# A change to a kernel

A Trainium2 kernel in raw Bass. Each change is traced through the code before it is run; then its result is given, and at the end why.

## The inputs

From the reference program:

~~~python
kernel_name = 'mk_seq_postln_d1_jaxref_r8_b17c87'
_drawn_inputs = setup_inputs
def setup_inputs(seed: int=0):
    np.random.seed(seed)
    _w = jnp.asarray
    def _L0_attn_setup():
        import jax, jax.numpy as jnp
        import numpy as np
        B, N, D = (8, 128, 512)
        H = 8
        HEAD_DIM = D // H
        E = HEAD_DIM // H
        key = jax.random.key(seed)
        ks = jax.random.split(key, 7)
        s = 0.02
        return {'x': jax.random.normal(ks[0], (B, N, D), dtype=jnp.float32), 'Wqk_w': jax.random.normal(ks[1], (2 * HEAD_DIM, D), dtype=jnp.float32) * s, 'Wqk_b': jnp.zeros((2 * HEAD_DIM,), dtype=jnp.float32), 'Wv_w': jax.random.normal(ks[2], (HEAD_DIM, D), dtype=jnp.float32) * s, 'Wv_b': jnp.zeros((HEAD_DIM,), dtype=jnp.float32), 'Wo_w': jax.random.normal(ks[3], (D, HEAD_DIM), dtype=jnp.float32) * s, 'Wo_b': jnp.zeros((D,), dtype=jnp.float32)}
    _L0_attn_in = _L0_attn_setup()
    def _L0_ffn_setup():
        import jax, jax.numpy as jnp
        import numpy as np
        H = 512
        I = 1792
        G = 128
        def dequant(q, s, g=G):
            O, In = q.shape
            return (q.reshape(O, In // g, g).astype(s.dtype) * s[:, :, None]).reshape(O, In)
        key = jax.random.key(seed)
        ks = jax.random.split(key, 7)
        x = jax.random.normal(ks[0], (2, 256, H), dtype=jnp.float32)
        def mk_qlinear(kq, ksc, out_d, in_d):
            q = jax.random.randint(kq, (out_d, in_d), -8, 8, dtype=jnp.int32)
            s = jax.random.uniform(ksc, (out_d, in_d // G), dtype=jnp.float32, minval=0.005, maxval=0.02)
            return (q, s)
        gate_q, gate_s = mk_qlinear(ks[1], ks[2], I, H)
        up_q, up_s = mk_qlinear(ks[3], ks[4], I, H)
        down_q, down_s = mk_qlinear(ks[5], ks[6], H, I)
        return {'x': x, 'gate_q': gate_q, 'gate_s': gate_s, 'up_q': up_q, 'up_s': up_s, 'down_q': down_q, 'down_s': down_s}
    _L0_ffn_in = _L0_ffn_setup()
    _d = {'L0_attn_x': _L0_attn_in['x'], 'L0_attn_Wqk_w': _L0_attn_in['Wqk_w'], 'L0_attn_Wqk_b': _L0_attn_in['Wqk_b'], 'L0_attn_Wv_w': _L0_attn_in['Wv_w'], 'L0_attn_Wv_b': _L0_attn_in['Wv_b'], 'L0_attn_Wo_w': _L0_attn_in['Wo_w'], 'L0_attn_Wo_b': _L0_attn_in['Wo_b'], 'L0_ffn_gate_q': _L0_ffn_in['gate_q'], 'L0_ffn_gate_s': _L0_ffn_in['gate_s'], 'L0_ffn_up_q': _L0_ffn_in['up_q'], 'L0_ffn_up_s': _L0_ffn_in['up_s'], 'L0_ffn_down_q': _L0_ffn_in['down_q'], 'L0_ffn_down_s': _L0_ffn_in['down_s']}
    _x0 = _d['L0_attn_x']
    _d['L0_attn_x'] = jax.random.normal(jax.random.fold_in(jax.random.key(seed), 1), (2, 1024, 512), dtype=_x0.dtype)
    del _x0
    return _d
def setup_inputs(seed=0):
    import zlib
    import numpy as np
    out = dict(_drawn_inputs(seed))
    spreads = {'L0_attn_Wqk_b': (0.0, 0.8), 'L0_attn_Wv_b': (0.0, 0.8), 'L0_attn_Wo_b': (0.0, 0.1)}
    factors = {'L0_attn_Wqk_w': 8.0, 'L0_attn_Wv_w': 8.0, 'L0_attn_Wo_w': 8.0}
    for name, (base, spread) in spreads.items():
        noise = np.random.default_rng([zlib.crc32(name.encode()), seed]).standard_normal(out[name].shape)
        drawn = base * np.exp(spread * noise) if base else spread * noise
        out[name] = jnp.asarray(drawn.astype(out[name].dtype))
    for name, factor in factors.items():
        out[name] = (out[name] * factor).astype(out[name].dtype)
    return out
~~~

## The kernel

This version passes the check below. Parts that the changes do not touch are left out, as marked.

~~~python
from contextlib import ExitStack
import numpy as np
import concourse.bass as bass
from concourse import mybir
ALU = mybir.AluOpType
ACT = mybir.ActivationFunctionType
F32 = mybir.dt.float32
F16 = mybir.dt.float16
I32 = mybir.dt.int32
AX = mybir.AxisListType
P = 128
B, N, D = 2, 1024, 512
T = B * N
H, E = 8, 8
HD = H * E
I = 1792
C = D // P
G = I // P
TB = 512
NB = T // TB
BT = TB // P
KT = N // P
TH = H // 2
ROWS = P // 2
MROW = 4 * E
PARTS = 4 * (1 + N // TB)
VC = 32
HG = 4
NG = H // HG
STEPS = NG * KT
ALL = NB * STEPS
FG = HG * BT * 2
FIRST = NB * NG * FG
AHEAD = FG + 14
TILES = NB * G
LAG = 3
EARLY = 4
NM = 6
HELD = 4
LOW = 8
ROWS_D = G + 1
TINY = 2.0 ** -62
EPS = 1e-5
MINUS_ONES = float(np.array([0xBC00BC00], np.uint32).view(np.float32)[0])
def build(nc, x, xT, wqkT, bqk, wvT, bv, woT, bo, gq, gs, uq, us, dq, ds, ds_next, spread, out):
    ctx = ExitStack()
    with ctx:
        def sb(name, shape, dt):
            return ctx.enter_context(nc.sbuf_tensor(name, shape, dt))
        def sem(name):
            return ctx.enter_context(nc.semaphore(name))
# ... lines 52 to 86 left out
        SPAN = ROWS_D * D // P
        both = rows_low[:, 4, 0:2 * SPAN]
        own_s, next_s = [both[:, k * SPAN:(k + 1) * SPAN] for k in range(2)]
        tiny = rows_low[:, 5, 0:2 * SPAN]
        down_s = rows_low[:, 6, 0:SPAN]
        first_row = bo_s
        last_row, last_wd = [wob[:, k, :] for k in range(2)]
        scales = sb("scales", [P, 2 * G * C], F32)
        gs_s, us_s = [scales[:, k * G * C:(k + 1) * G * C].rearrange("p (g c) -> p g c", g=G) for k in range(2)]
        small = sb("small", [P, 2 * G * C], F32)
        ratio = sb("ratio", [P, 2 * G * C], F32)
        gr, ur = [ratio[:, k * G * C:(k + 1) * G * C].rearrange("p (g c) -> p g c", g=G) for k in range(2)]
        ident = sb("ident", [P, P], F32)
        mhalf = sb("mhalf", [P, BT], F32)
        warm = sb("warm", [P, 1], F32)
        still = sb("still", [P, TB], F16)
        avt = sb("avt", [P, 2, TB], F32)
        att = sb("att", [P, NB, BT, HD], F32)
        attT = sb("attT", [2 * HD, TB // 2], F32)
        rec = sb("rec", [P, BT, HG], F32)
        mxh = sb("mxh", [P, 2, HG * BT, 2], F32)
        mx = sb("mx", [P, 2, HG * BT], F32)
        mres = sb("mres", [P, HG * BT], F32)
        mp = sb("mp", [P, 2, 3 * HG * BT], F16)
        mrows = sb("mrows", [3 * HG * BT, 2, P], F16)
        ident16 = sb("ident16", [P, P], F16)
        st = sb("st", [P, BT, 6], F32)
        mv = sb("mv", [P, BT, 2], F32)
        veps = sb("veps", [P, BT], F32)
        rstd = sb("rstd", [P, BT], F32)
        ps = ctx.enter_context(nc.psum_tensor("ps", [P, 8, TB], F32))
        bank = [ps[:, k, :] for k in range(8)]
        AVB = 6
        VTB = (3, 2)
        gbank, ubank = (bank[4], bank[7]), (bank[5], bank[6])
        RING = (4, 5, 7)
        s_xt = [[sem(f"xt_loaded{k}_{c}") for c in range(C)] for k in range(2)]
        s_wqk = sem("qk_weights_loaded")
        s_bqk = sem("qk_bias_loaded")
# ... lines 126 to 148 left out
        s_topc = sem("row_maxima_combined")
        s_turned = sem("row_maxima_turned")
        s_row = sem("scale_row_steps")
        s_cast = sem("scales_spread")
        s_unit = sem("scales_in_place")
        s_scaled = sem("qk1_scaled")
        s_high = sem("qk_high_ready")
        s_low = sem("qk_low_ready")
        s_put = sem("rows_placed_in_psum")
        s_kept = sem("rows_kept_in_stack0")
        s_half = sem("second_half_q_rows_in_stack0")
        s_stk1 = [sem(f"rows_in_stack1_half{jj}") for jj in range(2)]
        s_rf = sem("ring_full")
        s_rr = sem("first_pass_reduced")
        s_m0 = sem("first_max_turn_read")
        s_of = sem("turn_full")
        s_read = sem("turn_read_by_act")
        s_aside = sem("turn_read_by_dve")
        s_norm = sem("attention_normalised")
        s_mxc = sem("maxima_combined")
        s_msp = sem("maxima_split")
        s_mrow = sem("max_parts_ready")
        s_mld = [sem(f"max_rows_in_stack{g}") for g in range(NG)]
        s_scf = sem("scores_full")
        s_exp = sem("exp_done")
        s_av = sem("av_step_done")
        s_ave = sem("av_evacuated")
        s_rec = sem("denominators_inverted")
        s_add = sem("attention_added")
        s_bn = sem("ln_stats_of_tile")
        s_st = sem("ln_mean_variance_ready")
        s_ve = sem("ln_variance_plus_eps")
        s_rstd = sem("ln_inverse_ready")
        s_x1 = sem("x1_ready")
        s_hi = sem("x1_high_ready")
        s_lo = sem("x1_low_ready")
        s_x1t = [sem(f"x1t_turned{u}") for u in range(NB)]
# ... lines 186 to 202 left out
        def firsts_at(n, pair):
            m = AHEAD + 4 * n + 2 * pair
            return range(m, min(m + 2, FIRST))
        def ring_uses_at(n, pair):
            uses = [("first", m) for m in firsts_at(n, pair)]
            if (n, pair) in TOPS_AT:
                uses.append((TOPS_AT[n, pair], 1))
            return uses
        TOPS_AT = {(2, 1): "tops", (4, 1): "cast"}
        before = [("first", n) for n in range(AHEAD)]
# ... lines 213 to 215 left out
        def ring_bank(*use):
            return bank[RING[ring_index[use] % 3]]
        def ring_count(*use):
            return ring_index[use] + 1
        def wait_ring_read(engine, kind, n):
            if kind == "first":
                engine.wait_ge(s_rr, n + 1)
            elif kind == "tops":
                engine.wait_ge(s_row, 6)
            elif kind == "cast":
                engine.wait_ge(s_unit, 6)
            else:
                engine.wait_ge(s_m0, 1)
        def turns_at(n, pair):
            if pair == 0:
                return []
            f, r = divmod(n + 3, KT)
            if r == 0 and f < NB * NG:
                return [("M", f, 0)]
            f, r = divmod(n - 9, KT)
            if r == 0 and 0 <= f < LASTF:
                return [("avT", f, 0)]
            r = n - STEPS
            if r == 2:
                return [("attT", 0, 0)]
            if r in WO_AT:
                return [("wo", 0, WO_AT.index(r))]
            return []
        WO_AT = (3, 4)
        LASTF = NB * NG - 2
        DRAIN = ALL - 11
        ASIDE = {DRAIN: ("attT", 1, 0), DRAIN + 1: ("wo", 1, 0), DRAIN + 3: ("wo", 1, 1), DRAIN + 4: ("avT", LASTF, 0),
# ... lines 248 to 251 left out
        def aside_bank(*use):
            return 4 if use[0] == "wo" else 7
        def before_in_bank(*use):
            return [other for other in aside[:aside.index(use)] if aside_bank(*other) == aside_bank(*use)][-1:]
        def aside_at(n, pair):
            return [ASIDE[n]] if pair and n in ASIDE else []
        tail = [("avT", NB * NG - 1, 0), ("attT", NB - 1, 0), ("wo", NB - 1, 0), ("wo", NB - 1, 1)]
        def in_shared_banks():
            order = []
            for n in range(ALL):
                for pair in range(2):
                    order += [("scores", n, pair)] + turns_at(n, pair)
            return order + tail
        shared = in_shared_banks()
        shared_index = {use: i for i, use in enumerate(shared)}
        all_turns = [use for n in range(ALL) for use in aside_at(n, 1) + turns_at(n, 1)] + tail
        turn_count = {use: i + 1 for i, use in enumerate(all_turns)}
        out_count = {use: i + 1 for i, use in enumerate(use for use in all_turns if use[0] != "avT" and use not in aside)}
        def wait_aside_read(engine, use):
            if use[0] == "avT":
                engine.wait_ge(s_norm, use[1] + 1)
            else:
                engine.wait_ge(s_aside, copy_count[use])
        def wait_attT(engine, u):
            if ("attT", u, 0) in copy_count:
                engine.wait_ge(s_aside, copy_count["attT", u, 0])
            else:
                engine.wait_ge(s_read, out_count["attT", u, 0])
        def shared_banks(*use):
            return 2 * ((shared_index[use] + 1) % 2)
        def wait_shared_read(engine, kind, n, k):
            if kind == "scores":
                engine.wait_ge(s_exp, 2 * n + k + 1)
            elif kind == "avT":
                engine.wait_ge(s_norm, n + 1)
            else:
                engine.wait_ge(s_read, out_count[kind, n, k])
        placed = [use for t in range(TH) for use in ((1, 0, t), (0, 0, t), (1, 1, t))]
        def put_bank(n):
            return bank[(0, 1, AVB)[n] if n < 3 else (AVB, 3)[(n - 3) % 2]]
        def half_slots(kind, part):
            return slice(part, part + 3, 2) if kind == 0 else slice(2 * part, 2 * part + 2)
        def place_rows(engine, jj):
            for kind in range(2):
                for part in range(2):
                    for slot in range(4)[half_slots(kind, part)]:
                        r, at = ROWS * jj + E * slot, kind * HD + jj * HD // 2
                        src = (high, low)[part][at:at + HD // 2, :]
                        if kind:
                            engine.dma_start(ks[1][r:r + E, :, :], src).then_inc(s_stk1[jj], 16)
                            continue
                        for k in range(N // TB):
                            engine.dma_start(qs[1][r:r + E, k, :, :], src[:, k * TB:(k + 1) * TB])\
                                .then_inc(s_stk1[jj], 16)
        def first_unit(n):
            u, r = divmod(n, H * BT * 2)
            g, r = divmod(r, FG)
            tt, r = divmod(r, BT * 4)
            qt, r = divmod(r, 4)
            half, jj = divmod(r, 2)
            return u, g, tt, qt, half, jj
# ... lines 313 to 326 left out
        PERIODS = max(p for p in slots if any(slots[p])) + 1
        LAST_ORDER = (0, 1, 2, 3)
        STATS_AT = {1: 5, 2: 12, 3: 19}
        RESULT_AT = (26, 34, 48)
        RESIDUAL_AT = 28
        LAST_ROW_AT = 49
        LAST_BLOCK = (NB - 1) * G
        residuals = [(k, j) for k in range(BT) for j in range(k + 1)]
        def residual_count(k, j):
            return residuals.index((k, j)) + 1
        def scaled_count(t, k):
            return t + 1 + (t >= LAST_BLOCK + k)
        def down_row(i):
            return rows_low[:, i, :] if i < LOW else rows_high[:, i - LOW, :]
        @block.sync
        def _(sp):
            def load_xt(b):
                for k in range(2):
                    if b == 0 and k == 0:
                        sp.dma_start(wqk_s[:], wqkT).then_inc(s_wqk, 16)
                    for c in range(C):
                        q0 = (2 * b + k) * TB
                        sp.dma_start(xt[k][:, c, :], xT[c, :, q0:q0 + TB]).then_inc(s_xt[k][c], 16)
                    if b == 0 and k == 0:
                        sp.dma_start(bqk_s[:], bqk).then_inc(s_bqk, 16)
# ... lines 352 to 357 left out
            def place_second_half():
                for jj in range(2):
                    for part in range(2):
                        for slot in range(4)[half_slots(0, part)]:
                            r = ROWS * jj + E * slot
                            src = (high, low)[part][jj * HD // 2:(jj + 1) * HD // 2, TB:2 * TB]
                            sp.dma_start(qs[0][r:r + E, 1, :, :], src).then_inc(s_half, 16)
            def max_rows(f):
                u, g = divmod(f, NG)
# ... lines 367 to 396 left out
            def turn_x1(u):
                for t in range(BT):
                    sp.wait_ge(s_lo, BT * u + t + 1)
                    if u >= 2 and t == 0:
                        sp.wait_ge(s_av, 2 * (u - 1) * 2 * STEPS)
                    sp.dma_start_transpose(x1t[u][:, t, :, :], split[:, t, :, :].rearrange("p s d -> p (s d)"))\
                        .then_inc(s_x1t[u], 16)
# ... lines 404 to 413 left out
            sp.wait_ge(s_xb, 2)
            sp.dma_start(first_row.unsqueeze(1), spread[0:1, :].partition_broadcast(P)).then_inc(s_first, 16)
            sp.dma_start(rows_low[:, 0:LOW, :], spread[1:LOW + 1, :].partition_broadcast(P)).then_inc(s_rows[0], 16)
            sp.wait_ge(s_av, 2 * ALL)
# ... lines 418 to 430 left out
        def _(pool):
# ... lines 432 to 441 left out
            for kind in range(2):
                for part in range(2):
                    for t in range(TH):
                        own = pick[:, kind, part, t, :].rearrange("p (j s e) -> p j s e", j=2, e=E)
                        src = ident[:, kind * HD:(kind + 1) * HD].rearrange("p (j e t) -> p j e t", j=2, t=TH)
                        nc.gpsimd.tensor_copy(own[:, :, half_slots(kind, part), :],
                                              src[:, :, :, t].unsqueeze(2).to_broadcast([P, 2, 2, E])).then_inc(s_pick, 1)
            pool.wait_ge(s_pick, 18)
            nc.gpsimd.tensor_copy(ident16[:], ident[:]).then_inc(s_id, 1)
# ... lines 451 to 462 left out
            def inverse(n, tiles=slice(0, BT), stats=0):
                pool.wait_ge(s_st, stats or n + 1)
                nc.gpsimd.tensor_scalar(veps[:, tiles], mv[:, tiles, 1], EPS, None, ALU.add).then_inc(s_ve, 1)
                pool.wait_ge(s_ve, n + 1)
                nc.gpsimd.tensor_tensor(rstd[:, tiles], veps[:, tiles], mhalf[:, tiles], ALU.pow).then_inc(s_rstd, 1)
            def split_max(f):
                part = [mp[:, f % 2, :].rearrange("p (j i q) -> p i j q", j=2, i=3)[:, i, :, :] for i in range(3)]
                top = mx[:, f % 2, :].rearrange("p (j q) -> p j q", j=2)
                rest = mres[:].rearrange("p (j q) -> p j q", j=2)
                pool.wait_ge(s_mxc, f + 1)
                nc.gpsimd.tensor_copy(part[0], top).then_inc(s_msp, 1)
                pool.wait_ge(s_msp, 3 * f + 1)
                nc.gpsimd.tensor_tensor(rest, top, part[0], ALU.subtract).then_inc(s_msp, 1)
                pool.wait_ge(s_msp, 3 * f + 2)
                nc.gpsimd.tensor_copy(part[1], rest).then_inc(s_msp, 1)
                pool.wait_ge(s_msp, 3 * f + 3)
                nc.gpsimd.tensor_tensor(part[2], rest, part[1], ALU.subtract).then_inc(s_mrow, 1)
            pool.wait_ge(s_fill, 6)
            def second_batch_parts():
                pool.wait_ge(s_unit, 6)
                pool.wait_ge(s_put, len(placed))
                pool.wait_ge(s_half, 16 * 8)
                nc.gpsimd.tensor_scalar(qkf, qkf, unit[:, 1:2], None, ALU.mult).then_inc(s_scaled, 1)
                pool.wait_ge(s_scaled, 1)
                nc.gpsimd.tensor_copy(high, qkf).then_inc(s_high, 1)
                pool.wait_ge(s_high, 3)
                nc.gpsimd.tensor_tensor(low, qkf, high, ALU.subtract).then_inc(s_low, 1)
            def load_weights(f):
                pool.wait_ge(s_mld[f % NG], 16 * 2 * (f // NG + 1))
                if f == 2:
                    for c in range(C):
# ... lines 494 to 506 left out
            def x1_parts(u, t):
                n = BT * u + t
                pool.wait_ge(s_x1, n + 1)
                if u and t == 0:
                    pool.wait_ge(s_x1t[u - 1], 16 * BT)
                nc.gpsimd.tensor_copy(split[:, t, 0, :], x1[:, n, :]).then_inc(s_hi, 1)
                pool.wait_ge(s_hi, n + 1)
                nc.gpsimd.tensor_tensor(split[:, t, 1, :], x1[:, n, :], split[:, t, 0, :], ALU.subtract)\
                  .then_inc(s_lo, 1)
            def apply(blk, t):
                x1_t = x1[:, blk * BT + t, :]
                nc.gpsimd.tensor_scalar(x1_t, x1_t, mv[:, t, 0:1], rstd[:, t:t + 1], ALU.subtract, ALU.mult)\
                  .then_inc(s_res, 1)
            def add_attention(u, t):
                n = BT * u + t
                pool.wait_ge(s_xb, u * TB // N + 1)
                pool.wait_ge(s_read, out_count["wo", u, t // 2])
                nc.gpsimd.tensor_tensor(x1[:, n, :], wob[:, t, :], x1[:, n, :], ALU.add).then_inc(s_add, 1)
            def add_bias(b):
                pool.wait_ge(s_bo, 16)
                pool.wait_ge(s_x[b], 16)
                half = x1[:, b * N // P:(b + 1) * N // P, :]
                nc.gpsimd.tensor_tensor(half, half, bo_s.unsqueeze(1).to_broadcast([P, N // P, D]), ALU.add)\
                  .then_inc(s_xb, 1)
            for f in range(2, NB * NG):
                split_max(f)
                if f == 2:
                    add_bias(0)
                if f in (2, 3, 4):
                    load_weights(f)
                if f == 6:
                    add_bias(1)
                if f == 3:
                    for t in range(BT):
                        add_attention(0, t)
            inverse(0)
            for t in range(BT):
                x1_parts(0, t)
            def add_result(blk, k):
                n = BT * blk + k
                pool.wait_ge(s_dr[k], G * (blk + 1))
                nc.gpsimd.tensor_tensor(x1[:, n, :], wob[:, k, :], x1[:, n, :], ALU.add).then_inc(s_tr, 1)
            def inner_parts(t):
                pool.wait_ge(s_us[t % 2], C * (t // 2 + 1))
                if t >= NM:
                    pool.wait_ge(s_df[BT - 1], t - NM + 1)
                nc.gpsimd.tensor_copy(mparts[:, 0, t % NM, :], sg[t % 2]).then_inc(s_mh, 1)
                pool.wait_ge(s_mh, t + 1)
                nc.gpsimd.tensor_tensor(mparts[:, 1, t % NM, :], sg[t % 2], mparts[:, 0, t % NM, :], ALU.subtract)\
                  .then_inc(s_ml, 1)
            def scale_residual(k, j):
                if k == 0:
                    pool.wait_ge(s_first, 16)
                    pool.wait_ge(s_rows[0], 16)
                if j:
                    pool.wait_ge(s_resid, residual_count(k, j) - 1)
                x1_t = x1[:, BT * (NB - 1) + k, :]
                nc.gpsimd.tensor_tensor(x1_t, x1_t, down_row(j - 1) if j else first_row, ALU.mult).then_inc(s_resid, 1)
            def last_tile():
                pool.wait_ge(s_rows[1], 16)
                pool.wait_ge(s_dq, 32)
                nc.gpsimd.tensor_tensor(last_row, down_row(G - 2), down_row(G - 1), ALU.mult).then_inc(s_lastw, 1)
                nc.gpsimd.tensor_tensor(last_wd, wd[:, G - 1, :], down_row(G - 1), ALU.mult).then_inc(s_lastw, 1)
            for t in range(BT):
                add_attention(NB - 1, t)
# ... lines 572 to 595 left out
        def _(act):
            def project_qk(b, k):
                act.wait_ge(s_proj, (1, 2, 4, 6)[2 * b + k])
                if b and k == 0:
                    act.wait_ge(s_low, 2)
                nc.scalar.activation(qkf[:, k * TB:(k + 1) * TB], bank[k], ACT.Identity, bias=bqk_s[:])\
                  .then_inc(s_projr, 1)
            def project_v(b):
                act.wait_ge(s_proj, (3, 5)[b])
                if b:
                    act.wait_ge(s_vt, b)
                else:
                    act.wait_ge(s_wv, 32)
                nc.scalar.activation(vtmp, bank[2], ACT.Identity, bias=bv_s[:]).then_inc(s_projr, 1)
            def high_parts():
                act.wait_ge(s_unit, 3)
                for k in range(2):
                    cols = slice(k * TB, (k + 1) * TB)
                    nc.scalar.activation(high[:, cols], qkf[:, cols], ACT.Copy, scale=unit[:, 0:1]).then_inc(s_high, 1)
            def place_v(b):
                act.wait_ge(s_vt, b + 1)
                if b == 0:
                    act.wait_ge(s_zero, 1)
                for k in range(2):
                    src = bank[VTB[b]].rearrange("p (t k h e) -> p t k h e", t=BT, k=2, h=H)[:, :, k, :, :]
                    nc.scalar.activation(vst[b][:, k * BT:(k + 1) * BT, :, 0:E], src, ACT.Copy).then_inc(s_vc, 1)
            def keep(n):
                kind, k, t = placed[n]
                act.wait_ge(s_put, n + 1)
                if kind:
                    nc.scalar.activation(ks[0][:, t, k * TB:(k + 1) * TB], put_bank(n), ACT.Identity,
                                         bias=kbias[:]).then_inc(s_kept, 1)
                else:
                    nc.scalar.activation(qs[0][:, k, t, :], put_bank(n), ACT.Copy).then_inc(s_kept, 1)
            def exps(n, pair):
                pi, at = 2 * n + pair, shared_banks("scores", n, pair)
                act.wait_ge(s_scf, pi + 1)
                if n >= 2 and pair == 0:
                    act.wait_ge(s_av, 2 * (n - 1))
                nc.scalar.activation(pbuf[:, pi % 4, :].rearrange("p (a n) -> p a n", a=2), ps[:, at:at + 2, :], ACT.Exp,
                                     scale=gamma[:, n // (ALL // B):n // (ALL // B) + 1]).then_inc(s_exp, 1)
            def av_out(f):
                act.wait_ge(s_av, 2 * (f + 1) * KT)
                if f >= 2:
                    act.wait_ge(s_of, turn_count["avT", f - 2, 0])
                nc.scalar.activation(avt[:, f % 2, :], bank[AVB], ACT.Copy).then_inc(s_ave, 1)
            def first_max_out():
                act.wait_ge(s_rf, ring_count("M", 0))
                nc.scalar.activation(mrows[:, 0, :], ring_bank("M", 0)[0:3 * HG * BT, :].bitcast(F16)[:, 0:P],
                                     ACT.Copy).then_inc(s_m0, 1)
            def max_out(f):
                act.wait_ge(s_of, turn_count["M", f, 0])
                if f >= 2:
                    act.wait_ge(s_mld[f % NG], 16 * 2 * (f // NG))
                src = bank[shared_banks("M", f, 0)][0:3 * HG * BT, :].bitcast(F16)[:, 0:P]
                nc.scalar.activation(mrows[:, f % 2, :], src, ACT.Copy).then_inc(s_read, 1)
            def wo_out(u, k):
                act.wait_ge(s_of, turn_count["wo", u, k])
                if u:
                    act.wait_ge(s_add, 2 * k + 2)
                at = shared_banks("wo", u, k)
                nc.scalar.activation(wob[:, 2 * k:2 * k + 2, :], ps[:, at:at + 2, :], ACT.Copy).then_inc(s_read, 1)
            def att_out(u):
                act.wait_ge(s_of, turn_count["attT", u, 0])
                nc.scalar.activation(attT[:], bank[shared_banks("attT", u, 0)][:, 0:TB // 2], ACT.Copy).then_inc(s_read, 1)
            def turn_out(kind, u, k):
                if kind == "attT":
                    att_out(u)
                if kind == "wo":
                    wo_out(u, k)
                if kind == "M":
                    max_out(u)
            act.wait_ge(s_const, 1)
            nc.scalar.activation(warm[:], mhalf[:, 0:1], ACT.Identity)
            act.wait_ge(s_bqk, 16)
            for k in range(2):
                project_qk(0, k)
            high_parts()
            act.wait_ge(s_fill, 3)
            for n in range(3):
                keep(n)
            project_v(0)
            keep(3)
            place_v(0)
            for n in range(4, 9):
# ... lines 681 to 697 left out
            av_out(NB * NG - 1)
            act.wait_ge(s_ratio, 1)
            act.wait_ge(s_av, 2 * ALL)
            def scale_gate(t, c):
                act.wait_ge(s_gf[t % 2], C * (t // 2) + c + 1)
                nc.scalar.activation(gbank[t % 2], gbank[t % 2], ACT.Copy, scale=gr[:, t % G, c:c + 1])\
                  .then_inc(s_gs[t % 2], 1)
            def scale_up(t, c):
                act.wait_ge(s_uf[t % 2], C * (t // 2) + c + 1)
                nc.scalar.activation(ubank[t % 2], ubank[t % 2], ACT.Copy, scale=ur[:, t % G, c:c + 1])\
                  .then_inc(s_us[t % 2], 1)
            def silu(t):
                act.wait_ge(s_gf[t % 2], C * (t // 2 + 1))
                if t >= 2:
                    act.wait_ge(s_ml, t - 1)
                nc.scalar.activation(sg[t % 2], gbank[t % 2], ACT.Silu, scale=gs_s[:, t % G, C - 1:C])\
                  .then_inc(s_gs[t % 2], 1)
            def slot(p, k):
                for what, *args in slots[p][k]:
                    if what == "tail":
                        turn_out(*args)
# ... lines 719 to 738 left out
        def _(pe):
            def projections(b):
                def qk(k, c):
                    pe.wait_ge(s_xt[k][c], 16 * (b + 1))
                    if b and c == 0:
                        pe.wait_ge(s_kept, k + 1)
                    mm = nc.tensor.matmul(bank[k], wqk_s[:, c, :], xt[k][:, c, :], start=(c == 0), stop=(c == C - 1))
                    if c == C - 1:
                        mm.then_inc(s_proj, 1)
                def v(c):
                    if b and c == 0:
                        pe.wait_ge(s_projr, 3)
                    if b:
                        pe.wait_ge(s_xt[1][c], 32)
                    for k in range(2):
                        mm = nc.tensor.matmul(bank[2][k * HD:(k + 1) * HD, :], wv_s[:, c, :], xt[k][:, c, :],
                                              start=(c == 0), stop=(c == C - 1))
                    if c == C - 1:
                        mm.then_inc(s_proj, 1)
                def vt():
                    pe.wait_ge(s_projr, (3, 5)[b])
                    if b == 0:
                        pe.wait_ge(s_unit, 3)
                    for t in range(BT):
                        mm = nc.tensor.transpose(bank[VTB[b]][:, t * P:(t + 1) * P], vtmp[:, t * P:(t + 1) * P], ident[:])
                    mm.then_inc(s_vt, 1)
# ... lines 765 to 767 left out
                return [(qk, k, c) for k in range(2) for c in range(C)] + [(v, 0), (v, 1), (turn_tops, 0, bank[3]), (v, 2),
                                                                           (cast_scales, 0, bank[3]), (v, 3), (vt,)]
            def turn_tops(b, dst):
                pe.wait_ge(s_topc, b + 1)
                if b == 0:
                    pe.wait_ge(s_id, 2)
                nc.tensor.transpose(dst[0:1, 0:P], tops[:, 2:3], ident[:]).then_inc(s_rf if b else s_turned, 1)
            def cast_scales(b, dst):
                pe.wait_ge(s_row, 5 * (b + 1))
                if b == 0:
                    pe.wait_ge(s_pick, 1)
                nc.tensor.matmul(dst[:, P:P + 3], onerow[:], row[0:1, 4:7], start=True, stop=True)\
                  .then_inc(s_rf if b else s_cast, 1)
            def put(n):
                kind, k, t = placed[n]
# ... lines 783 to 794 left out
            def first_pass(n):
# ... lines 796 to 806 left out
                nc.tensor.matmul(ring_bank("first", n), qs[b][rows, k, t, qt * P:(qt + 1) * P],
                                 ks[b][rows, t, half * TB:(half + 1) * TB], start=True, stop=True).then_inc(s_rf, 1)
            def turn_maxima(f, dst):
                pe.wait_ge(s_mrow, f + 1)
                return nc.tensor.transpose(dst[0:3 * HG * BT, :].bitcast(F16)[:, 0:P], mp[:, f % 2, :], ident16[:])
# ... lines 812 to 823 left out
            def turn(kind, u, k):
                if (kind, u, k) in aside:
                    wait_ring_read(pe, "first", FIRST - 1)
                    for other in before_in_bank(kind, u, k):
                        wait_aside_read(pe, other)
                    at = aside_bank(kind, u, k)
                else:
                    i = shared_index[kind, u, k]
                    wait_shared_read(pe, *shared[i - 2])
                    at = shared_banks(kind, u, k)
                dst = bank[at]
                if kind == "M":
                    mm = turn_maxima(u, dst)
                elif kind == "avT":
                    pe.wait_ge(s_ave, u + 1)
                    for t in range(BT):
                        mm = nc.tensor.transpose(dst[:, t * P:(t + 1) * P], avt[:, u % 2, t * P:(t + 1) * P], ident[:])
                elif kind == "attT":
                    pe.wait_ge(s_norm, NG * (u + 1))
                    for t in range(0, BT, 2):
                        mm = nc.tensor.transpose(dst[:, t * HD:(t + 2) * HD],
                                                 att[:, u, t:t + 2, :].rearrange("p t n -> p (t n)"), ident[:])
                else:
                    if k == 0:
                        pe.wait_ge(s_wo, 16)
                        wait_attT(pe, u)
                    for j in range(2):
                        rows = slice(j * HD, (j + 1) * HD)
                        mm = nc.tensor.matmul(bank[at + j], attT[rows, k * P:(k + 1) * P], wo_s[rows, :],
                                              start=True, stop=True)
                mm.then_inc(s_of, 1)
            def scores(n, pair):
                u, s = divmod(n, STEPS)
                g, kt = divmod(s, KT)
                b, k = divmod(u, N // TB)
                pi = 2 * n + pair
                if kt == 0 and pair == 0:
# ... lines 861 to 900 left out
            def piece(p):
                p[0](*p[1:])
# ... lines 903 to 941 left out
            def gate(t, c):
                blk, i = divmod(t, G)
                if t >= 2 or c:
                    pe.wait_ge(s_gs[t % 2], C * (t // 2) + c)
                for a in range(2):
                    mm = nc.tensor.matmul(gbank[t % 2], wg[:, c, i * P:(i + 1) * P], x1v[blk][:, a, c, :, :],
                                          start=(c == 0 and a == 0), stop=(a == 1), skip_group_check=True)
                mm.then_inc(s_gf[t % 2], 1)
            def up(t, c):
                blk, i = divmod(t, G)
                if t >= 2 or c:
                    pe.wait_ge(s_us[t % 2], C * (t // 2) + c)
                elif t == 1:
                    pe.wait_ge(s_ave, NB * NG)
                for a in range(2):
                    mm = nc.tensor.matmul(ubank[t % 2], wu[:, c, i * P:(i + 1) * P], x1v[blk][:, a, c, :, :],
                                          start=(c == 0 and a == 0), stop=(a == 1), skip_group_check=True)
                mm.then_inc(s_uf[t % 2], 1)
            def down(t, k):
                blk, i = divmod(t, G)
                if t == 0 and k == 0:
                    pe.wait_ge(s_dq, 32)
                    pe.wait_ge(s_read, len(out_count))
                if t:
                    pe.wait_ge(s_dr[k], scaled_count(t - 1, k))
                if t == TILES - 1:
                    if k == 0:
                        pe.wait_ge(s_us[t % 2], C * (t // 2 + 1))
                        pe.wait_ge(s_lastw, 2)
                    nc.tensor.matmul(bank[k], sg[t % 2][:, k * P:(k + 1) * P], last_wd, start=False, stop=True,
                                     skip_group_check=True).then_inc(s_df[k], 1)
                    return
                if k == 0:
                    pe.wait_ge(s_ml, t + 1)
                for a in range(2):
                    mm = nc.tensor.matmul(bank[k], mparts[:, a, t % NM, k * P:(k + 1) * P], wd[:, i, :],
                                          start=(i == 0 and a == 0), stop=(a == 1), skip_group_check=True)
                mm.then_inc(s_df[k], 1)
            def slot(p, k):
                for what, *args in slots[p][k]:
                    if what == "tail":
                        turn(*args)
                    else:
                        down(*args)
            pe.wait_ge(s_gu, 16 * 2 * C)
            pe.wait_ge(s_aside, len(copied))
            pe.wait_ge(s_norm, LASTF + 1)
            for p in range(PERIODS):
                if p < TILES and p % G == 0:
                    pe.wait_ge(s_x1t[p // G], 16 * BT)
                for k, (group, c) in enumerate(((gate, 0), (up, 0), (gate, 1), (up, 1))):
                    if p < TILES:
                        group(p, c)
                    if 1 <= p <= TILES:
                        group(p - 1, c + 2)
                    slot(p, k)
        @block.vector
        def _(dve):
            nc.vector.memset(still[:].bitcast(F32), 1.0).then_inc(s_still, 1)
            nc.vector.memset(mhalf[:], -0.5).then_inc(s_const, 1)
            nc.vector.memset(arena[:, 2:4, :], 0.0).then_inc(s_zero, 1)
            dve.wait_ge(s_zero, 1)
            for b in range(B):
                nc.vector.memset(vst[b][:, :, :, E:E + 1], float(HD) ** 0.5)
            def row_maxima(b, k):
                dve.wait_ge(s_projr, (1, 2, 4, 6)[2 * b + k])
                nc.vector.tensor_reduce(tops[:, k:k + 1], qkf[:, k * TB:(k + 1) * TB], AX.X, ALU.max,
                                        apply_absolute_value=True).then_inc(s_top, 1)
            def combine_tops(b):
                dve.wait_ge(s_top, 2 * b + 2)
                nc.vector.tensor_tensor(tops[:, 2:3], tops[:, 0:1], tops[:, 1:2], ALU.max).then_inc(s_topc, 1)
            def scale_row(b):
                if b:
                    dve.wait_ge(s_rf, ring_count("tops", 1))
                else:
                    dve.wait_ge(s_turned, 1)
                at = ring_bank("tops", 1) if b else bank[3]
                src = at[0:1, 0:P].rearrange("p (a n) -> p a n", a=2)
                nc.vector.tensor_reduce(row[:, 0:2], src, AX.X, ALU.max).then_inc(s_row, 1)
                dve.wait_ge(s_row, 5 * b + 1)
                nc.vector.tensor_scalar(row[:, 0:2], row[:, 0:2], 2.0 ** -100, 1.0 / 32, ALU.max, ALU.mult)\
                  .then_inc(s_row, 1)
                dve.wait_ge(s_row, 5 * b + 2)
                bits = row[:, :].bitcast(I32)
                nc.vector.tensor_scalar(bits[:, 2:4], bits[:, 0:2], 0x7F800000, None, ALU.bitwise_and).then_inc(s_row, 1)
                dve.wait_ge(s_row, 5 * b + 3)
                nc.vector.reciprocal(row[:, 4:6], row[:, 2:4]).then_inc(s_row, 1)
                nc.vector.tensor_tensor(row[:, 6:7], row[:, 2:3], row[:, 3:4], ALU.mult).then_inc(s_row, 1)
            def place_scales(b):
                if b:
                    dve.wait_ge(s_rf, ring_count("cast", 1))
                else:
                    dve.wait_ge(s_cast, 1)
                at = ring_bank("cast", 1) if b else bank[3]
                for kind in range(2):
                    own = slice(kind * HD, (kind + 1) * HD)
                    nc.vector.tensor_copy(unit[own, b:b + 1], at[own, P + kind:P + kind + 1]).then_inc(s_unit, 1)
                nc.vector.tensor_copy(gamma[:, b:b + 1], at[:, P + 2:P + 3]).then_inc(s_unit, 1)
            def low_parts():
                dve.wait_ge(s_unit, 3)
                for k in range(2):
                    cols = slice(k * TB, (k + 1) * TB)
                    dve.wait_ge(s_high, k + 1)
                    nc.vector.scalar_tensor_tensor(out=low[:, cols], in0=qkf[:, cols], scalar=unit[:, 0:1],
                                                   in1=high[:, cols], op0=ALU.mult, op1=ALU.subtract).then_inc(s_low, 1)
            def reduce(n):
                u, g, tt, qt, half, jj = first_unit(n)
                f, qh = NG * u + g, (2 * jj + tt) * BT + qt
                dve.wait_ge(s_rf, ring_count("first", n))
                nc.vector.tensor_reduce(mxh[:, f % 2, qh, half:half + 1], ring_bank("first", n), AX.X, ALU.max)\
                  .then_inc(s_rr, 1)
            def combine(f):
                wait_ring_read(dve, "first", (f + 1) * FG - 1)
                if f == 2:
                    dve.wait_ge(s_rf, ring_count("M", 0))
                elif f > 2:
                    dve.wait_ge(s_of, turn_count["M", f - 2, 0])
                nc.vector.tensor_tensor(mx[:, f % 2, :], mxh[:, f % 2, :, 0], mxh[:, f % 2, :, 1], ALU.max)\
                  .then_inc(s_mxc, 1)
            def normalise(f):
                dve.wait_ge(s_of, turn_count["avT", f, 0])
                u, g = divmod(f, NG)
                at = aside_bank("avT", f, 0) if f == LASTF else shared_banks("avT", f, 0)
                src = bank[at].rearrange("p (t h v) -> p t h v", t=BT, h=HG)
                nc.vector.reciprocal(rec[:], src[:, :, :, E]).then_inc(s_rec, 1)
                dve.wait_ge(s_rec, f + 1)
                dst = att[:, u, :, g * HG * E:(g + 1) * HG * E].rearrange("p t (h e) -> p t h e", h=HG)
                nc.vector.tensor_tensor(dst, src[:, :, :, 0:E], rec[:].unsqueeze(3).to_broadcast([P, BT, HG, E]),
                                        ALU.mult).then_inc(s_norm, 1)
            def attention_stats(u, t):
                if 0 < u < NB - 1:
                    dve.wait_ge(s_aside, copy_count["wo", u, t // 2] - 1 + t % 2)
                else:
                    dve.wait_ge(s_add, (BT if u else 0) + t + 1)
                nc.vector.bn_stats(st[:, t, :], x1[:, u * BT + t, :]).then_inc(s_bn, 1)
            def mean_variance(n):
                dve.wait_ge(s_bn, BT * (n + 1))
                if n > NB:
                    dve.wait_ge(s_res, BT * (n - NB))
                elif n:
                    dve.wait_ge(s_x1, BT * n)
                for t in range(BT):
                    op = nc.vector.bn_aggr(mv[:, t, :], st[:, t, :])
                op.then_inc(s_st, 1)
            def apply(u, tiles=range(BT)):
                dve.wait_ge(s_rstd, u + 1)
                for t in tiles:
                    x1_t = x1[:, u * BT + t, :]
                    nc.vector.tensor_scalar(x1_t, x1_t, mv[:, t, 0:1], rstd[:, t:t + 1], ALU.subtract, ALU.mult)\
                      .then_inc(s_x1, 1)
            def scale_ratios():
                dve.wait_ge(s_sc, 32)
                nc.vector.tensor_tensor(small[:], scales[:], scales[:], ALU.mult).then_inc(s_raw, 1)
                dve.wait_ge(s_raw, 1)
                nc.vector.tensor_scalar(small[:], small[:], TINY * TINY / 4, TINY, ALU.is_lt, ALU.mult).then_inc(s_raw, 1)
                dve.wait_ge(s_raw, 2)
                nc.vector.tensor_tensor(scales[:], small[:], scales[:], ALU.add).then_inc(s_raw, 1)
                dve.wait_ge(s_raw, 3)
                nc.vector.reciprocal(small[:], scales[:]).then_inc(s_raw, 1)
                dve.wait_ge(s_raw, 4)
                own, after, to = [tile[:].rearrange("p (a n) -> p a n", n=C) for tile in (scales, small, ratio)]
                nc.vector.tensor_tensor(to[:, :, 0:C - 1], own[:, :, 0:C - 1], after[:, :, 1:C], ALU.mult)\
                  .then_inc(s_ratio, 1)
            def down_ratios():
                dve.wait_ge(s_ds, 32)
                nc.vector.tensor_tensor(tiny, both, both, ALU.mult).then_inc(s_draw, 1)
                dve.wait_ge(s_draw, 1)
                nc.vector.tensor_scalar(tiny, tiny, TINY * TINY / 4, TINY, ALU.is_lt, ALU.mult).then_inc(s_draw, 1)
                dve.wait_ge(s_draw, 2)
                nc.vector.tensor_tensor(both, tiny, both, ALU.add).then_inc(s_draw, 1)
                dve.wait_ge(s_draw, 3)
                nc.vector.reciprocal(down_s, next_s).then_inc(s_draw, 1)
                dve.wait_ge(s_draw, 4)
                nc.vector.tensor_tensor(down_s, own_s, down_s, ALU.mult).then_inc(s_draw, 1)
            def att_out(u):
                dve.wait_ge(s_of, turn_count["attT", u, 0])
                nc.vector.tensor_copy(attT[:], bank[aside_bank("attT", u, 0)][:, 0:TB // 2]).then_inc(s_aside, 1)
            def add_output(u, t):
                x1_t = x1[:, u * BT + t, :]
                dve.wait_ge(s_xb, u * TB // N + 1)
                dve.wait_ge(s_of, turn_count["wo", u, t // 2])
                nc.vector.tensor_tensor(x1_t, bank[aside_bank("wo", u, t // 2) + t % 2], x1_t, ALU.add).then_inc(s_aside, 1)
            for k in range(2):
# ... lines 1125 to 1129 left out
            def first(n):
                reduce(n)
                if (n + 1) % FG == 0:
                    combine(n // FG)
            for n, use in enumerate(before):
                if use[0] == "first":
                    first(use[1])
                if n == 38:
                    row_maxima(1, 0)
            for n in range(ALL):
                if n == 1:
                    row_maxima(1, 1)
                    combine_tops(1)
                for pair in range(2):
                    for kind, m in ring_uses_at(n, pair):
                        if kind == "first":
                            first(m)
                        elif kind == "tops":
                            scale_row(1)
                        else:
                            place_scales(1)
                    for kind, f, _ in turns_at(n, pair):
                        if kind == "avT":
                            normalise(f)
            for k in range(BT):
                attention_stats(0, k)
            mean_variance(0)
            att_out(1)
            down_ratios()
            for t in range(2):
                add_output(1, t)
            apply(0)
            scale_ratios()
            for t in range(2, BT):
                add_output(1, t)
            normalise(LASTF)
            att_out(2)
            for t in range(BT):
                add_output(2, t)
            def scale_up(t, c):
                dve.wait_ge(s_uf[t % 2], C * (t // 2) + c + 1)
                nc.vector.tensor_scalar(ubank[t % 2], ubank[t % 2], ur[:, t % G, c:c + 1], None, ALU.mult)\
                  .then_inc(s_us[t % 2], 1)
            def product(t):
                dve.wait_ge(s_uf[t % 2], C * (t // 2 + 1))
                dve.wait_ge(s_gs[t % 2], C * (t // 2 + 1))
                nc.vector.scalar_tensor_tensor(out=sg[t % 2], in0=ubank[t % 2], scalar=us_s[:, t % G, C - 1:C],
                                               in1=sg[t % 2], op0=ALU.mult, op1=ALU.mult).then_inc(s_us[t % 2], 1)
            def down_out(t, k):
                blk, i = divmod(t, G)
# ... lines 1180 to 1195 left out
                if t == TILES - 2:
                    dve.wait_ge(s_lastw, 1)
                    by = last_row
                nc.vector.tensor_tensor(dst, bank[k], by, ALU.mult).then_inc(s_dr[k], 1)
            def result_stats(blk, k):
                if blk == NB - 1:
                    dve.wait_ge(s_df[k], TILES)
                    nc.vector.bn_stats(st[:, k, :], bank[k]).then_inc(s_bn, 1)
                    return
                dve.wait_ge(s_tr, BT * blk + k + 1)
                nc.vector.bn_stats(st[:, k, :], x1[:, BT * blk + k, :]).then_inc(s_bn, 1)
            def slot(p, k):
                for what, *args in slots[p][k]:
                    if what == "tail":
                        if args[0] == "avT":
                            normalise(args[1])
                    else:
                        down_out(*args)
# ... lines 1214 to 1251 left out
def kernel(L0_attn_x, L0_attn_Wqk_w, L0_attn_Wqk_b, L0_attn_Wv_w, L0_attn_Wv_b, L0_attn_Wo_w, L0_attn_Wo_b,
# ... lines 1253 to 1282 left out
    args = [nc.dram_tensor(name, a.shape, mybir.dt.from_np(a.dtype), kind="ExternalInput").ap()
            for name, a in arrays.items()]
    out = nc.dram_tensor("out", (T // P, P, D), F32, kind="ExternalOutput").ap()
    spread = nc.dram_tensor("down_ratios", (ROWS_D, D), F32).ap()
# ... lines 1287 to 1290 left out
~~~

## The check

Each version is built for the chip and then run in the instruction-level simulator with its race detector on. The run must end, and the outputs must be finite and agree with the reference within bounds. A version can fail by a data race, a semaphore race, a deadlock, NaN or inf, wrong values, a read of memory that it has not written, or a refusal by the build. The simulator fills memory that was never written with NaN and refuses most reads of bytes that still belong to an earlier tile. The race detector takes semaphore waits and drains, with what follows from them, as order. Queue order serves between TensorE's matmuls and transposes, except in the row-tile case below; on another engine it does not order a compute instruction's write after an earlier compute instruction's read, whatever the distance. It also counts as data races, when nothing orders them, two engines on one PSUM bank and 32-partition quadrant, reads included; two matmuls from different row tiles of one tiling mode into one bank and quadrant; and two Pool instructions in which different Q7 cores both read or both write the same 16 partitions, the cores being counted from each operand's start partition. A wait on an engine's compute instruction covers its earlier compute instructions. Most reads of SBUF or PSUM bytes last written under another tensor's name are refused, padding included.

## Change 1, to the kernel above

~~~diff
--- before.py
+++ after.py
@@ -104,6 +104,7 @@
         att = sb("att", [P, NB, BT, HD], F32)
         attT = sb("attT", [2 * HD, TB // 2], F32)
         rec = sb("rec", [P, BT, HG], F32)
+        av_s = sb("av_s", [P, BT, HG, E + 1], F32)
         mxh = sb("mxh", [P, 2, HG * BT, 2], F32)
         mx = sb("mx", [P, 2, HG * BT], F32)
         mres = sb("mres", [P, HG * BT], F32)
@@ -164,7 +165,9 @@
         s_of = sem("turn_full")
         s_read = sem("turn_read_by_act")
         s_aside = sem("turn_read_by_dve")
-        s_norm = sem("attention_normalised")
+        s_norm = sem("attention_normalised_by_pool")
+        s_normd = sem("attention_normalised_by_dve")
+        s_avc = sem("turned_sums_copied")
         s_mxc = sem("maxima_combined")
         s_msp = sem("maxima_split")
         s_mrow = sem("max_parts_ready")
@@ -269,7 +272,7 @@
         out_count = {use: i + 1 for i, use in enumerate(use for use in all_turns if use[0] != "avT" and use not in aside)}
         def wait_aside_read(engine, use):
             if use[0] == "avT":
-                engine.wait_ge(s_norm, use[1] + 1)
+                engine.wait_ge(s_normd, use[1] - LASTF + 1)
             else:
                 engine.wait_ge(s_aside, copy_count[use])
         def wait_attT(engine, u):
@@ -282,8 +285,10 @@
         def wait_shared_read(engine, kind, n, k):
             if kind == "scores":
                 engine.wait_ge(s_exp, 2 * n + k + 1)
+            elif kind == "avT" and n < LASTF:
+                engine.wait_ge(s_avc, n + 1)
             elif kind == "avT":
-                engine.wait_ge(s_norm, n + 1)
+                engine.wait_ge(s_normd, n - LASTF + 1)
             else:
                 engine.wait_ge(s_read, out_count[kind, n, k])
         placed = [use for t in range(TH) for use in ((1, 0, t), (0, 0, t), (1, 1, t))]
@@ -528,7 +533,15 @@
                 half = x1[:, b * N // P:(b + 1) * N // P, :]
                 nc.gpsimd.tensor_tensor(half, half, bo_s.unsqueeze(1).to_broadcast([P, N // P, D]), ALU.add)\
                   .then_inc(s_xb, 1)
+            def normalise(f):
+                u, g = divmod(f, NG)
+                pool.wait_ge(s_rec, f + 1)
+                pool.wait_ge(s_avc, f + 1)
+                dst = att[:, u, :, g * HG * E:(g + 1) * HG * E].rearrange("p t (h e) -> p t h e", h=HG)
+                nc.gpsimd.tensor_tensor(dst, av_s[:, :, :, 0:E], rec[:].unsqueeze(3).to_broadcast([P, BT, HG, E]), ALU.mult)\
+                  .then_inc(s_norm, 1)
             for f in range(2, NB * NG):
+                normalise(f - 2)
                 split_max(f)
                 if f == 2:
                     add_bias(0)
@@ -658,7 +671,15 @@
             def att_out(u):
                 act.wait_ge(s_of, turn_count["attT", u, 0])
                 nc.scalar.activation(attT[:], bank[shared_banks("attT", u, 0)][:, 0:TB // 2], ACT.Copy).then_inc(s_read, 1)
+            def copy_sums(f):
+                act.wait_ge(s_of, turn_count["avT", f, 0])
+                if f:
+                    act.wait_ge(s_norm, f)
+                src = bank[shared_banks("avT", f, 0)].rearrange("p (t h v) -> p t h v", t=BT, h=HG)
+                nc.scalar.activation(av_s[:], src[:, :, :, 0:E + 1], ACT.Copy).then_inc(s_avc, 1)
             def turn_out(kind, u, k):
+                if kind == "avT" and u < LASTF:
+                    copy_sums(u)
                 if kind == "attT":
                     att_out(u)
                 if kind == "wo":
@@ -839,7 +860,10 @@
                     for t in range(BT):
                         mm = nc.tensor.transpose(dst[:, t * P:(t + 1) * P], avt[:, u % 2, t * P:(t + 1) * P], ident[:])
                 elif kind == "attT":
-                    pe.wait_ge(s_norm, NG * (u + 1))
+                    if u == NB - 1:
+                        pe.wait_ge(s_normd, NG)
+                    else:
+                        pe.wait_ge(s_norm, NG * (u + 1))
                     for t in range(0, BT, 2):
                         mm = nc.tensor.transpose(dst[:, t * HD:(t + 2) * HD],
                                                  att[:, u, t:t + 2, :].rearrange("p t n -> p (t n)"), ident[:])
@@ -985,7 +1009,7 @@
                         down(*args)
             pe.wait_ge(s_gu, 16 * 2 * C)
             pe.wait_ge(s_aside, len(copied))
-            pe.wait_ge(s_norm, LASTF + 1)
+            pe.wait_ge(s_normd, 1)
             for p in range(PERIODS):
                 if p < TILES and p % G == 0:
                     pe.wait_ge(s_x1t[p // G], 16 * BT)
@@ -1058,7 +1082,14 @@
                     dve.wait_ge(s_of, turn_count["M", f - 2, 0])
                 nc.vector.tensor_tensor(mx[:, f % 2, :], mxh[:, f % 2, :, 0], mxh[:, f % 2, :, 1], ALU.max)\
                   .then_inc(s_mxc, 1)
+            def inverse_of_sums(f):
+                dve.wait_ge(s_avc, f + 1)
+                if f:
+                    dve.wait_ge(s_norm, f)
+                nc.vector.reciprocal(rec[:], av_s[:, :, :, E]).then_inc(s_rec, 1)
             def normalise(f):
+                if f == LASTF:
+                    dve.wait_ge(s_norm, LASTF)
                 dve.wait_ge(s_of, turn_count["avT", f, 0])
                 u, g = divmod(f, NG)
                 at = aside_bank("avT", f, 0) if f == LASTF else shared_banks("avT", f, 0)
@@ -1067,7 +1098,7 @@
                 dve.wait_ge(s_rec, f + 1)
                 dst = att[:, u, :, g * HG * E:(g + 1) * HG * E].rearrange("p t (h e) -> p t h e", h=HG)
                 nc.vector.tensor_tensor(dst, src[:, :, :, 0:E], rec[:].unsqueeze(3).to_broadcast([P, BT, HG, E]),
-                                        ALU.mult).then_inc(s_norm, 1)
+                                        ALU.mult).then_inc(s_normd, 1)
             def attention_stats(u, t):
                 if 0 < u < NB - 1:
                     dve.wait_ge(s_aside, copy_count["wo", u, t // 2] - 1 + t % 2)
@@ -1148,9 +1179,9 @@
                             scale_row(1)
                         else:
                             place_scales(1)
-                    for kind, f, _ in turns_at(n, pair):
+                    for kind, f, _ in turns_at(n - 1, pair):
                         if kind == "avT":
-                            normalise(f)
+                            inverse_of_sums(f)
             for k in range(BT):
                 attention_stats(0, k)
             mean_variance(0)
~~~

### Trace

1. The diff, in order.
- New SBUF tensor `av_s` [P,4,4,9] fp32, 576 bytes a partition.
- `s_norm` becomes Pool's count; new `s_normd` (DVE) and `s_avc` (ACT).
- `wait_aside_read` for avT: `s_normd >= use[1] - LASTF + 1`.
- `wait_shared_read` for avT: `s_avc` below LASTF, else `s_normd`.
- Pool gains `normalise(f)`, called with `f - 2` before each `split_max(f)`.
- ACT gains `copy_sums(f)`, PSUM to `av_s`, called from `turn_out`.
- PE attT waits: `s_normd >= NG` for u=3, else `s_norm >= NG*(u+1)`; before the feed-forward loop `s_normd >= 1`.
- DVE gains `inverse_of_sums`, run at `turns_at(n - 1, pair)`; its `normalise` waits `s_norm >= LASTF` for f=6 and increments `s_normd`.

2. Constants: NB=4, NG=2, KT=8, STEPS=16, ALL=64, LASTF=6. The avT turns for f=0..5 fall at n=9,17,25,33,41,49, pair 1. M turns for f=1..7 fall at n=5,13,21,29,37,45,53. attT 0 is at n=18, wo 0 at 19 and 20. The inverses fall at n=10,18,26,34,42,50. At n=0, `turns_at(-1, 1)` gives divmod(2,8)=(0,2), divmod(-10,8)=(-2,6) and r=-17, hence nothing. All six inverses are reached.

3. Counts. Pool runs `range(2, 8)` with f-2 = 0..5, so `s_norm` ends at 6, which is LASTF. DVE `normalise` runs for f=6 and 7, so `s_normd` ends at 2. `s_rec` gets six inverses, then 7 and 8 from `normalise`; its own waits `f + 1` are 7 and 8. `s_avc` ends at 6, and its largest wait is 6. Each semaphore has one incrementing engine, and nothing clears it. Could an old `s_norm` wait now be too large? attT 1 asks 4, attT 2 asks 6, attT 3 uses `s_normd >= 2`. None exceeds its total.

4. Operands. The PSUM source viewed "p (t h v)" has v=32 for 4*4*32=512 columns; `0:E + 1` takes nine, matching `av_s`. ACT reads PSUM and writes fp32 SBUF, which is allowed. Pool's operands `av_s`, `rec`, `att` are all SBUF, so the Trainium skill's PSUM rule (GpSimd cannot access PSUM) is kept. Its operands all start at partition 0, so core shares match. DVE reads column E, the denominator, written by the same copy. The arithmetic is the same product as before.

5. First use, f=0: PE transposes into a shared bank and raises `s_of`; ACT waits for it, writes `av_s`, `s_avc`=1. DVE waits 1, writes `rec`, `s_rec`=1. Pool waits for both, writes att[:,0,...], `s_norm`=1. Is each read after its write? Yes, by `pool.wait_ge(s_rec, f + 1)` and `pool.wait_ge(s_avc, f + 1)`.

6. Reuse, f=1: does ACT overwrite `av_s` while it is read? `act.wait_ge(s_norm, f)` waits for Pool's normalise(0), which had itself waited on `s_rec` 1, so DVE's reading is also covered. Does DVE overwrite `rec` while Pool reads? `dve.wait_ge(s_norm, f)` closes it. The last trip: DVE normalise(6) overwrites `rec` after `dve.wait_ge(s_norm, LASTF)`. Between normalise(6) and (7), rec's read and rewrite share an engine; program order alone does not close that. `pe.wait_ge(s_normd, 1)` precedes avT 7 on PE, and DVE waits on that turn's `s_of`; closed.

7. Bank reuse. The use two places after avT f waits `s_avc >= f+1`; ACT is now the only reader for f<6, so it suffices. Aside avT 6 maps to `s_normd >= 1`, tail avT 7 to 2: wo (3,0) has shared[i-2] = avT 7 and waits for 2. No PE write meets an unfinished DVE read. The wait on `s_norm` before attT 0, 1 and 2 covers Pool's two writes of each `att[:, u]`.

8. Tail calls: `turn_out("avT", 7, 0)` fails `u < LASTF`, so ACT makes no extra copy. avT is excluded from `out_count`, and `copy_sums` raises only `s_avc`, leaving `s_read` intact.

9. Deadlock through Pool. M 2 (n=13) needs split_max(2), now behind normalise(0), whose inputs arrive at n=9 and n=10. M 3 (n=21) needs normalise(1), from n=17 and 18. M 7 (n=53) needs normalise(5), from n=49 and 50. No cycle there. ACT's copy_sums(3) at n=33 needs normalise(2), behind `load_weights(3)` and `add_attention(0, t)`; these already preceded split_max(4), needed at n=29. copy_sums(4) at n=41 needs normalise(3), behind `load_weights(4)`, which already preceded split_max(5), needed at n=37. Both demands come later than an existing one.

10. The tightest point is attT 0 at n=18: `s_norm >= 2` needs normalise(1), behind `load_weights(2)`, formerly demanded only by M 3 at n=21. Its printed wait is `s_mld[0] >= 64`, the max rows of f=2, which follow M 2 at n=13 and serve scores from n=16. The rest of `load_weights` is left out; no printed line ties it to n=18 or later.

11. The same turn needs DVE's inverse(1) at (18,1), after `first(120)` and `first(121)` (46+72+2=120). Does PE issue those two before attT 0? If the turn came first, PE would wait for Pool, Pool for DVE, and DVE for PE. PE's main loop is left out, so its order inside (18,1) stays unseen. DVE lists ring uses before turns in the same pair. No printed line makes the cycle. Neither index ends a group of 32, so no `combine` intervenes.

12. ACT's main loop is also left out. `copy_sums` requires `av_out(f)` earlier on ACT, since PE's avT waits `s_ave`. exps(9,0) already waits `s_av >= 16`, so `av_out(0)` can finish before the n=9 turn; its place is unseen.

13. Weighing: every printed buffer handoff and count closes. The riskiest new access is ACT's rewrite of `av_s`, closed by `act.wait_ge(s_norm, f)`. The residual risk is a wait cycle at n=18 through unprinted PE order or `load_weights`. The forecast is a pass, with deadlock the leading alternative.

Verdict before the run: it passes the check (chance of passing: 72 in 100).

### Result

The version passed the check.

## Why change 1 passed

A near version failed with a data race:

~~~text
PsumBankConflict: PSUM bank conflict (core 0): Activation READ(ps) and the earlier DVE READ(ps) both use PSUM bank 0, partitions 0-31, and nothing orders them: the earlier instruction is DVE instruction #118 and engine Activation is only synchronized with DVE instructions through #114.
Prior Instruction I-6184 : DVE Reciprocal wait:S[turn_full]>=2 out=[dt.float32@rec_set:[[16, 128], [1, 16]]] in=[dt.float32@ps_set+8:[[4096, 128], [32, 16]]]  update:S[denominators_inverted]++1
[cut]
~~~

From that version to this one (the hunks that bear on the fault; one other is left out):

~~~diff
--- before.py
+++ after.py
@@ -105,5 +105,5 @@
         attT = sb("attT", [2 * HD, TB // 2], F32)
         rec = sb("rec", [P, BT, HG], F32)
-        av_s = sb("av_s", [P, BT, HG, E], F32)
+        av_s = sb("av_s", [P, BT, HG, E + 1], F32)
         mxh = sb("mxh", [P, 2, HG * BT, 2], F32)
         mx = sb("mx", [P, 2, HG * BT], F32)
@@ -287,5 +287,4 @@
                 engine.wait_ge(s_exp, 2 * n + k + 1)
             elif kind == "avT" and n < LASTF:
-                engine.wait_ge(s_rec, n + 1)
                 engine.wait_ge(s_avc, n + 1)
             elif kind == "avT":
@@ -678,5 +677,5 @@
                     act.wait_ge(s_norm, f)
                 src = bank[shared_banks("avT", f, 0)].rearrange("p (t h v) -> p t h v", t=BT, h=HG)
-                nc.scalar.activation(av_s[:], src[:, :, :, 0:E], ACT.Copy).then_inc(s_avc, 1)
+                nc.scalar.activation(av_s[:], src[:, :, :, 0:E + 1], ACT.Copy).then_inc(s_avc, 1)
             def turn_out(kind, u, k):
                 if kind == "avT" and u < LASTF:
@@ -1084,14 +1083,17 @@
                 nc.vector.tensor_tensor(mx[:, f % 2, :], mxh[:, f % 2, :, 0], mxh[:, f % 2, :, 1], ALU.max)\
                   .then_inc(s_mxc, 1)
+            def inverse_of_sums(f):
+                dve.wait_ge(s_avc, f + 1)
+                if f:
+                    dve.wait_ge(s_norm, f)
+                nc.vector.reciprocal(rec[:], av_s[:, :, :, E]).then_inc(s_rec, 1)
             def normalise(f):
+                if f == LASTF:
+                    dve.wait_ge(s_norm, LASTF)
                 dve.wait_ge(s_of, turn_count["avT", f, 0])
                 u, g = divmod(f, NG)
                 at = aside_bank("avT", f, 0) if f == LASTF else shared_banks("avT", f, 0)
                 src = bank[at].rearrange("p (t h v) -> p t h v", t=BT, h=HG)
-                if f:
-                    dve.wait_ge(s_norm, min(f, LASTF))
                 nc.vector.reciprocal(rec[:], src[:, :, :, E]).then_inc(s_rec, 1)
-                if f < LASTF:
-                    return
                 dve.wait_ge(s_rec, f + 1)
                 dst = att[:, u, :, g * HG * E:(g + 1) * HG * E].rearrange("p t (h e) -> p t h e", h=HG)
@@ -1178,7 +1180,7 @@
                         else:
                             place_scales(1)
-                    for kind, f, _ in turns_at(n, pair):
+                    for kind, f, _ in turns_at(n - 1, pair):
                         if kind == "avT":
-                            normalise(f)
+                            inverse_of_sums(f)
             for k in range(BT):
                 attention_stats(0, k)
~~~

The easiest place to break was PSUM bank 0, where avT 0 is turned: `copy_sums` on ACT reads it, and in the near version DVE's reciprocal read it too. Both started from the turn's `s_of`, and nothing ordered them.

The message names DVE `Reciprocal wait:S[turn_full]>=2`, reading column 8 of each 32-column group (`ps_set+8`), against an Activation read. M 1 is turn 1 and avT 0 is turn 2, and avT 0 has shared index 21, hence bank 0. The Activation instruction is not printed in full; it is likely `copy_sums(0)`.

In this version ACT copies `src[:, :, :, 0:E + 1]`, so the denominator reaches `av_s`. DVE then does `dve.wait_ge(s_avc, f + 1)` and reads `av_s[:, :, :, E]` from SBUF. For f=0..5 ACT is the bank's only reader, so the next PE user needs only `s_avc`, and dropping its `s_rec` wait is sound.

Rewrites of `av_s`, and those of `rec` up to DVE's `normalise(6)`, wait for `s_norm`, which Pool raises after waiting on both `s_rec` and `s_avc`. For f=6 and 7 only DVE reads the turned bank.

The deciding rule, two engines on one bank and quadrant with reads included, is in the message. The Trainium skill's PSUM page states it too, as a hardware error.

The trace in hindsight. The forecast was right. Step 7 decided it: "ACT is now the only reader for f<6". Steps 5 and 6 close the SBUF handoffs that replace DVE's PSUM read. The trace never spelled out the two-reader bank conflict as a danger, but its facts exclude it.

One phrase in step 10 is false: "formerly demanded only by M 3 at n=21". M 4 at n=29 also needed it, since `split_max(4)` follows `load_weights(2)` on Pool, as do the `s_add` waits. M 3 was the earliest of these demands, and the conclusion stands. The other counts agree on recounting.

Steps 10 to 12 left PE's order at n=18, the hidden part of `load_weights` and the place of `av_out` open. The passing run settles that none of them makes a deadlock.

To carry over. When a turned PSUM result gains a copy by a second engine, check that the first engine no longer reads that bank unordered, reads against reads included, and that every value it still needs is in the SBUF copy it waits for.
